# A change to a kernel

A Trainium2 kernel in raw Bass. Each change is traced through the code before it is run; then its result is given, and at the end why.

## The kernel

This version passes the check below. Parts that the changes do not touch are left out, as marked.

~~~python
from contextlib import ExitStack
import numpy as np
import concourse.bass as bass
import concourse.mybir as mybir
F32 = mybir.dt.float32
F32R = mybir.dt.float32r
I32 = mybir.dt.int32
ALU = mybir.AluOpType
ACT = mybir.ActivationFunctionType
AX = mybir.AxisListType
class Buffers:
    pass
B, C, D = 32, 64, 1024
STYLE = 128
P = 128
NPAIR = B // 2
H = D // 2
DOWN_PAIRS, R_PAIRS, E_PAIRS = 3, 4, 4
NE, RANK = 64, 16
KR = NE * RANK
GROUPS = ((0, 384), (384, 768), (768, NE + KR))
ONES, QCOLS = 2, 342
KT = D // P
TAPS = 3
LAYERS = 4
SCALE = 1.0 / float(np.sqrt(C * TAPS ** 2))
# ... lines 27 to 32 left out
def program(nc, t):
    with ExitStack() as outer:
        def sem(name):
            return outer.enter_context(nc.semaphore(name))
        def tensor(stack, name, shape, dt):
            return stack.enter_context(nc.sbuf_tensor(name, shape, dt))
        conv_ps = [outer.enter_context(nc.psum_tensor(f"conv_ps{i}", [P, 512], F32)) for i in range(2)]
        fold_ps = [outer.enter_context(nc.psum_tensor(f"fold_ps{i}", [P, 512], F32)) for i in range(2)]
        prod_ps = [outer.enter_context(nc.psum_tensor(f"prod_ps{i}", [P, 512], F32)) for i in range(2)]
        turn_ps = [outer.enter_context(nc.psum_tensor(f"turn_ps{i}", [P, 512], F32)) for i in range(2)]
# ... lines 43 to 48 left out
        style_tab = tensor(outer, "style_tab", [P, LAYERS, B], F32)
        demod_tab = tensor(outer, "demod_tab", [P, LAYERS, B], F32)
# ... lines 51 to 54 left out
        S = Buffers()
        S.link = sem("link")
        S.edges_clear = sem("edges_clear")
        S.edges_loaded = sem("edges_loaded")
        S.edges_copied = sem("edges_copied")
        S.ident_ready = sem("ident_ready")
        S.eps_ready = sem("eps_ready")
        S.pool_link = sem("pool_link")
        S.style_loaded, S.taps_loaded, S.cols_loaded = sem("style_loaded"), sem("taps_loaded"), sem("cols_loaded")
        S.w1_loaded, S.f3_loaded, S.w2_loaded = sem("w1_loaded"), sem("f3_loaded"), sem("w2_loaded")
        S.down_loaded, S.up_loaded, S.turn_loaded = sem("down_loaded"), sem("up_loaded"), sem("turn_loaded")
        S.down_blurred, S.up_blurred, S.turn_blurred = sem("down_blurred"), sem("up_blurred"), sem("turn_blurred")
        S.hi = {g: sem(f"hi_{g}") for g in ("w1", "f3", "f2", "turn", "w2", "down")}
        S.lo = {g: sem(f"lo_{g}") for g in ("w1", "f3", "f2", "turn", "w2", "down")}
        S.down_ready = sem("down_ready")
        S.scale3_ready = sem("scale3_ready")
        S.a_hi_ready, S.a_lo_ready = sem("a_hi_ready"), sem("a_lo_ready")
        S.style_done = sem("style_done")
        S.style_sq_ready = sem("style_sq_ready")
        S.style_tab_ready = sem("style_tab_ready")
        S.pads_ready = sem("pads_ready")
        S.tiles_cleared = sem("tiles_cleared")
        S.sides_cleared = sem("sides_cleared")
        S.down_wide = sem("down_wide")
        S.three_ready = sem("three_ready")
        S.head_blurred = {g: sem(f"head_blurred_{g}") for g in ("down", "f2", "turn")}
        S.squares_done = sem("squares_done")
        S.tables_ready = sem("tables_ready")
        S.inner_done = sem("inner_done")
        S.inner_ready = sem("inner_ready")
        S.root_ready = sem("root_ready")
        S.bias4_ready = sem("bias4_ready")
        S.edge_ready = sem("edge_ready")
        S.edge_done = sem("edge_done")
        S.edges_done = sem("edges_done")
        S.fold3_done = sem("fold3_done")
        S.fold_in_hi = sem("fold_in_hi")
        S.fold_in_ready = sem("fold_in_ready")
        S.fold3_ready = sem("fold3_ready")
        S.fold2_done = sem("fold2_done")
        S.fold3_hi = sem("fold3_hi")
        S.fold2_ready = sem("fold2_ready")
        S.fold2_lo = sem("fold2_lo")
        S.cond_done = sem("cond_done")
        S.cond_out = sem("cond_out")
        S.fold2_hi = sem("fold2_hi")
        S.xin_loaded0 = sem("xin_loaded0")
        S.xin_loaded1 = sem("xin_loaded1")
        S.layer1_done = sem("layer1_done")
        S.xin_hi = sem("xin_hi")
        S.xin_split = sem("xin_split")
        S.cond_ready = sem("cond_ready")
        S.layer1_scaled = sem("layer1_scaled")
        S.layer1_hi = sem("layer1_hi")
        S.layer1_ready = sem("layer1_ready")
        S.turned = sem("turned")
        S.xt_hi = sem("xt_hi")
        S.xt_ready = sem("xt_ready")
        S.x1_ready = sem("x1_ready")
        S.hidden_done = sem("hidden_done")
        S.gated = sem("gated")
        S.gated_turned = sem("gated_turned")
        S.hgt_ready = sem("hgt_ready")
        S.out_done = sem("out_done")
        S.top_max = sem("top_max")
        S.exp_ready = sem("exp_ready")
        S.hgt_hi = sem("hgt_hi")
        S.tail = sem("tail")
        S.res_loaded = sem("res_loaded")
        S.slot_loaded = [sem(f"slot_loaded{k}") for k in range(SLOTS)]
        S.rowsum_read = sem("rowsum_read")
        S.zeros_added = sem("zeros_added")
        S.biased = sem("biased")
        S.y_ready = sem("y_ready")
        S.x1_stored = sem("x1_stored")
        S.quant_loaded = sem("quant_loaded")
        S.consts_loaded = sem("consts_loaded")
        S.ident_clear = sem("ident_clear")
        S.ones_ready = sem("ones_ready")
        S.y_stored = sem("y_stored")
        S.last_stored = sem("last_stored")
        S.quant_ready = sem("quant_ready")
        S.nibble_ready = sem("nibble_ready")
        S.b_hi_ready = sem("b_hi_ready")
        S.b_lo_ready = sem("b_lo_ready")
        S.a_loaded = [sem(f"a_loaded{k}") for k in range(KT)]
        S.b_loaded = [sem(f"b_loaded{k}") for k in range(KT)]
        x_pairs, out_pairs = t["x"], t["out"]
        def low(out, whole, hi):
            return nc.vector.tensor_tensor(out, whole, hi.bitcast(F32), ALU.subtract)
        link_count = [0]
        def link(v, ins):
            link_count[0] += 1
            ins.then_inc(S.link, 1)
            v.wait_ge(S.link, link_count[0])
        def products(out, stationary, hi, lo, moving_hi, moving_lo):
            n = len(stationary)
            for i, w in enumerate(stationary):
                nc.tensor.matmul(out, hi(w), moving_hi(i), start=(i == 0), stop=False)
                nc.tensor.matmul(out, hi(w), moving_lo(i), start=False, stop=False)
                last = nc.tensor.matmul(out, lo(w), moving_hi(i), start=False, stop=(i == n - 1))
            return last
        def tiles(w):
            return lambda q: w[:, q, :]
        def windows(w):
            return lambda q: w[:, q * C:q * C + P]
# ... lines 161 to 175 stand in the diff
            T = lambda n, s: tensor(stack, f"L{L}_{n}", s, F32)
            s.down_three = T("down_three", [P, 4, C])
            s.down_raw, s.down_sum = T("down_raw", [P, 4, C]), T("down_sum", [P, 2, C])
# ... lines 179 to 185 stand in the diff
            if not L:
                s.three = T("three", [P, P])
            s.turn_raw, s.turn_out, s.turn_in = T("turn_raw", [P, 11, C]), T("turn_out", [P, 8, C]), T("turn_in", [P, 8, C])
        def setup_edges(stack, L, s):
            T = lambda n, s, d=F32: tensor(stack, f"L{L}_{n}", s, d)
            s.w2_raw, s.turn = T("w2_raw", [P, 2 * P]), T("turn", [P, 8, C])
            s.x_edge = T("x_edge", [P, 2, B, 4])
            if not L:
                s.edge = [T("side0", [P, 2, 4, B]), T("side1", [P, 2, 3, B]), T("side2", [P, 2, 4, B])]
                s.scaled, s.turned = T("side_scaled", [P, 2, 3, B]), T("side_turned", [P, 2, 2, 2, B])
                return
            s.w2_hi, s.w2_lo = T("w2_hi", [P, 2, P], F32R), T("w2_lo", [P, 2, P], F32R)
            s.turn_hi, s.turn_lo = T("turn_hi", [P, 4, P], F32R), T("turn_lo", [P, 4, P], F32R)
            s.down_hi, s.down_lo = T("down_hi", [P, 5 * C], F32R), T("down_lo", [P, 5 * C], F32R)
            s.edge, s.edge_hi, s.edge_lo = [None] * 4, [None] * 4, [None] * 4
            for i in range(2):
                n = 4 - i
                s.edge[i], s.edge_hi[i], s.edge_lo[i] = T(f"side{i}", [P, 2, n, B]), T(f"side_hi{i}", [P, 2, n, B], F32R), T(f"side_lo{i}", [P, 2, n, B], F32R)
                s.edge[i + 2], s.edge_hi[i + 2], s.edge_lo[i + 2] = s.edge[i], s.edge_hi[i], s.edge_lo[i]
            s.scaled = T("side_scaled", [P, 2, 3, B])
        mod_b = lambda s, l: s.cols[:, l:l + 1]
        bias_of = lambda s, l: s.cols[:, LAYERS + l:LAYERS + l + 1]
        def first_loads(sp, L, s):
            sp.dma_start(s.head[:, :], t[f"L{L}_head"]).then_inc(S.style_loaded, 16)
            sp.dma_start(s.taps[:, :, :, :], t[f"L{L}_taps"]).then_inc(S.taps_loaded, 16)
            sp.dma_start(s.w1_raw[:, :], t[f"L{L}_w1"]).then_inc(S.w1_loaded, 16)
        def edge_weight_loads(sp, L, s):
            sp.dma_start(s.turn_raw[:, 3:8, :], t[f"L{L}_turn"]).then_inc(S.turn_loaded, 16)
            sp.dma_start(s.w2_raw[:, :], t[f"L{L}_w2"]).then_inc(S.w2_loaded, 16)
        def edge_loads(sp, s, samples):
            src = x_scratch.rearrange("p (two c) (f j) -> c (p two) f j", two=2, f=2)[:, samples, :, :]
            with nc.allow_non_contiguous_dma(reason="a few words of each row"):
                sp.dma_start(s.x_edge[0:C, 0, samples, 0:4], src[:, :, 0, 0:4]).then_inc(S.edges_loaded, 16)
                sp.dma_start(s.x_edge[C:P, 0, samples, 1:4], src[:, :, 1, 0:3]).then_inc(S.edges_loaded, 16)
                sp.dma_start(s.x_edge[0:C, 1, samples, 0:3], src[:, :, 0, H - 3:H]).then_inc(S.edges_loaded, 16)
                sp.dma_start(s.x_edge[C:P, 1, samples, 0:4], src[:, :, 1, H - 4:H]).then_inc(S.edges_loaded, 16)
        EDGES_LOADED = (16, 16 + 4 * 16)
        def edge_copies(v, s, bufs):
            v.wait_ge(S.x1_ready, 2 * NPAIR + 1)
            v.wait_ge(S.edges_clear, 1)
            for two in range(2):
                n = B - 2 + two
                rows = bufs.res[two * C:(two + 1) * C, :].rearrange("c (f j) -> c f j", f=2)
                nc.vector.tensor_copy(s.x_edge[0:C, 0, n, 0:4], rows[:, 0, 0:4])
                nc.vector.tensor_copy(s.x_edge[C:P, 0, n, 1:4], rows[:, 1, 0:3])
                nc.vector.tensor_copy(s.x_edge[0:C, 1, n, 0:3], rows[:, 0, H - 3:H])
                last = nc.vector.tensor_copy(s.x_edge[C:P, 1, n, 0:4], rows[:, 1, H - 4:H])
            last.then_inc(S.edges_copied, 1)
        tables_ps = (turn_ps[0], fold_ps[0])
        inner_ps = (turn_ps[1], fold_ps[0])
        def style_tensor(pe, L, s):
            pe.wait_ge(S.style_loaded, 16 * (L + 1))
            for l in range(LAYERS):
                last = nc.tensor.matmul(tables_ps[L][:, 64 + l * B:64 + (l + 1) * B], s.mod_wT[:, l, :], s.style_T, start=True, stop=True)
# ... lines 240 to 253 stand in the diff
        def tile_group(s, group):
            if group == "w1":
                return flat2(w1_hi), flat2(w1_lo), s.w1_raw[:, :]
            if group == "f3":
                return flat2(fold3_hi), flat2(fold3_lo), s.f3_raw[:, :]
            if group == "f2":
                return fold2_hi[:, :], fold2_lo[:, :], flat2(s.up)
            if group == "w2":
                return flat2(s.w2_hi), flat2(s.w2_lo), s.w2_raw[:, :]
            if group == "turn":
                return flat2(s.turn_hi), flat2(s.turn_lo), flat2(s.turn)
            return s.down_hi[:, :], s.down_lo[:, :], flat2(s.down)
        def tile_hi(L, s, group):
            hi, _, raw = tile_group(s, group)
            scale = SCALE if group in ("w1", "f3", "w2") else 1.0
            nc.scalar.activation(hi, raw, ACT.Identity, scale=scale).then_inc(S.hi[group], 1)
        def raw_lo(v, L, s, group):
            hi, lo, raw = tile_group(s, group)
            v.wait_ge(S.hi[group], L + 1 if group in FOLD_GROUPS else L)
            nc.vector.scalar_tensor_tensor(out=lo, in0=raw, scalar=SCALE, in1=hi.bitcast(F32), op0=ALU.mult, op1=ALU.subtract).then_inc(S.lo[group], 1)
        def blurred_lo(pool, L, s, group):
            hi, lo, blurred = tile_group(s, group)
            pool.wait_ge(S.hi[group], L + 1 if group in FOLD_GROUPS else L)
            nc.gpsimd.tensor_tensor(lo, blurred, hi.bitcast(F32), ALU.subtract).then_inc(S.lo[group], 1)
        def act_down(act, L, s):
            act.wait_ge(S.down_blurred, L)
            nc.scalar.activation(down_T[:, :, :], s.down[:, 1:4, :], ACT.Identity).then_inc(S.down_ready, 1)
        def act_root(act, L, s):
# ... lines 282 to 284 left out
            nc.scalar.activation(s.root[:, :], tables_ps[L][:, 256:256 + LAYERS * B], ACT.Sqrt, bias=eps_col[:, 0:1],
# ... lines 286 to 310 left out
        def head_turn(act, s):
            act.wait_ge(S.head_blurred["turn"], 1)
            blocks = head_ps["turn"][:, :].rearrange("p (h j c) -> p h j c", h=2, j=4)
            for n, two in enumerate((slice(0, 4, 3), slice(2, 0, -1))):
                last = nc.scalar.activation(s.turn[:, 4 * n:4 * n + 4, :].rearrange("p (h j) c -> p h j c", h=2), blocks[:, ::-1, two, :],
# ... lines 316 to 325 left out
        def head_edge_tensor(pe, s, layer):
            sides = lambda ps, j: ps[:, 0:2 * j * B].rearrange("p (s j) -> p s j", s=2)
            part = lambda k, i, j: s.edge[k][:, :, i:i + j, :].rearrange("p s j b -> p s (j b)")
            def sums(out, stationary, moving):
# ... lines 330 to 334 left out
            if layer in (0, 2):
# ... lines 336 to 338 left out
                last = sums(sides(prod_ps[0], 3), [raw[:, i * P:(i + 1) * P] for i in range(2)], [part(layer, i, 3) for i in range(2)])
            elif layer == 1:
                pe.wait_ge(S.turn_blurred, 1)
                w = s.turn[:, :, :].rearrange("p q c -> p (q c)")
                for m in range(2):
                    last = sums(sides(prod_ps[m], 2), [w[:, (2 * m + i) * P:(2 * m + i + 1) * P] for i in range(2)], [part(1, i, 2) for i in range(2)])
            else:
                pe.wait_ge(S.down_wide, 1)
                w = s.down[:, :, :].rearrange("p q c -> p (q c)")
                for side in range(2):
                    last = sums(prod_ps[1][:, side * B:(side + 1) * B], [w[:, q * C:q * C + P] for q in (2 + side, 1 + side, side)],
                                [s.edge[1][:, side, i, :] for i in range(3)])
            last.then_inc(S.edge_done, 1)
        def head_edge_vector(v, s, step):
            V = nc.vector
            lo_half, hi_half = slice(0, C), slice(C, P)
            def wide(tab, like, rows=slice(0, P)):
                return tab[rows, :].unsqueeze(1).broadcast_to([rows.stop - rows.start, like, B])
            six = lambda ap: ap[:, :, :, :].rearrange("p s j b -> p (s j) b")
            blocks = lambda ps, n: ps[:, 0:n * B].rearrange("p (j b) -> p j b", b=B)
            if step == 0:
                v.wait_ge(S.edges_loaded, 16)
                for side in range(2):
                    last = V.tensor_tensor(s.edge[0][:, side, :, :], s.x_edge[:, side, :, :].rearrange("p b j -> p j b"),
                                           wide(style_tab[:, 0, :], 4), ALU.mult)
                last.then_inc(S.edge_ready, 1)
            if step == 1:
# ... lines 366 to 368 left out
                link(v, V.scalar_tensor_tensor(out=six(s.scaled), in0=blocks(prod_ps[0], 6), scalar=SCALE, in1=wide(scale1, 6), op0=ALU.mult, op1=ALU.mult))
                for side, rows, src, dst in ((0, lo_half, slice(0, 3), slice(0, 3)), (0, hi_half, slice(0, 2), slice(1, 3)),
                                             (1, lo_half, slice(1, 3), slice(0, 2)), (1, hi_half, slice(0, 3), slice(0, 3))):
                    last = V.tensor_tensor(s.edge[1][rows, side, dst, :], s.scaled[rows, side, src, :], wide(bias1, src.stop - src.start, rows), ALU.add)
                last.then_inc(S.edge_ready, 1)
            if step == 2:
# ... lines 375 to 377 left out
                link(v, last)
                for m, side, rows, src, dst in ((0, 0, lo_half, slice(0, 2), slice(0, 3, 2)), (0, 0, hi_half, slice(0, 1), slice(2, 3)),
                                                (0, 1, lo_half, slice(1, 2), slice(1, 2)), (0, 1, hi_half, slice(0, 2), slice(1, 4, 2)),
                                                (1, 0, slice(0, P), slice(0, 2), slice(1, 4, 2)), (1, 1, slice(0, P), slice(0, 2), slice(0, 3, 2))):
                    last = V.tensor_tensor(s.edge[2][rows, side, dst, :], s.turned[rows, m, side, src, :], wide(s.bias2, len(range(4)[src]), rows), ALU.add)
                link(v, last)
                V.tensor_tensor(s.edge[2][lo_half, 0, 0, :], s.edge[2][lo_half, 0, 0, :], s.edge2[lo_half, :], ALU.add)
                V.tensor_tensor(s.edge[2][hi_half, 1, 3, :], s.edge[2][hi_half, 1, 3, :], s.edge2[hi_half, :], ALU.add).then_inc(S.edge_ready, 1)
            if step == 3:
                v.wait_ge(S.edge_done, 3)
                link(v, V.scalar_tensor_tensor(out=six(s.scaled), in0=blocks(prod_ps[0], 6), scalar=SCALE, in1=wide(scale3, 6), op0=ALU.mult, op1=ALU.mult))
                V.tensor_tensor(six(s.edge[1]), six(s.scaled), wide(s.bias3, 6), ALU.add).then_inc(S.edge_ready, 1)
            if step == 4:
                v.wait_ge(S.edge_done, 4)
                link(v, V.tensor_tensor(cond_edge[:, :, :], blocks(prod_ps[1], 2), wide(demod_tab[:, 3, :], 2), ALU.mult))
                V.tensor_scalar(cond_edge[:, :, :], cond_edge[:, :, :], bias_of(s, 3), None, ALU.add).then_inc(S.edges_done, 1)
# ... lines 394 to 409 left out
        def blur_down(pool, L, s):
            G = nc.gpsimd
            pool.wait_ge(S.down_loaded, 16 * (L + 1))
            pool_link(pool, G.tensor_scalar(s.down_three[:, :, :], s.down_raw[:, :, :], 3 * SCALE / 8, None, ALU.mult))
            pool_link(pool, G.tensor_scalar(s.down_raw[:, :, :], s.down_raw[:, :, :], SCALE / 8, None, ALU.mult))
            G.tensor_tensor(s.down[:, 1:4:2, :], s.down_three[:, 0:4:3, :], s.down_raw[:, 1:3, :], ALU.add)
            pool_link(pool, G.tensor_tensor(s.down_sum[:, :, :], s.down_three[:, 1:3, :], s.down_raw[:, 0:4:3, :], ALU.add))
            G.tensor_tensor(s.down[:, 2, :], s.down_sum[:, 0, :], s.down_sum[:, 1, :], ALU.add).then_inc(S.down_blurred, 1)
        def blur_up(pool, L, s):
            G = nc.gpsimd
            pool.wait_ge(S.up_loaded, 16 * (L + 1))
            pool_link(pool, G.tensor_scalar(s.up[:, 1:5, :], s.up[:, 1:5, :], SCALE / 4, None, ALU.mult))
            G.tensor_tensor(s.up_sum[:, 0, :], s.up[:, 3, :], s.up[:, 1, :], ALU.add)
            pool_link(pool, G.tensor_tensor(s.up_sum[:, 1, :], s.up[:, 2, :], s.up[:, 4, :], ALU.add))
            pool_link(pool, G.tensor_scalar(s.up_sum[:, :, :], s.up_sum[:, :, :], 3.0, None, ALU.mult))
            G.tensor_tensor(s.up[:, 2:4, :], s.up_sum[:, :, :], s.up[:, 2:4, :], ALU.add).then_inc(S.up_blurred, 1)
        def blur_turn(pool, L, s):
            G = nc.gpsimd
            pool.wait_ge(S.turn_loaded, 16 * (L + 1))
            pool_link(pool, G.tensor_scalar(s.turn_raw[:, 3:8, :], s.turn_raw[:, 3:8, :], SCALE / 4, None, ALU.mult))
            z = lambda shift: s.turn_raw[:, 3 - shift:11 - shift, :]
            G.tensor_tensor(s.turn_out[:, :, :], z(0), z(3), ALU.add)
            pool_link(pool, G.tensor_tensor(s.turn_in[:, :, :], z(1), z(2), ALU.add))
            pool_link(pool, G.tensor_scalar(s.turn_in[:, :, :], s.turn_in[:, :, :], 3.0, None, ALU.mult))
            for tile, (first, second) in enumerate(TURN_TILES):
                two = slice(first, second + 1, second - first) if second > first else slice(first, second - 1 if second else None, second - first)
                last = G.tensor_tensor(s.turn[:, 2 * tile:2 * tile + 2, :], s.turn_in[:, two, :], s.turn_out[:, two, :], ALU.add)
            last.then_inc(S.turn_blurred, 1)
        def sums_vector(v, L, s):
# ... lines 439 to 453 stand in the diff
            v.wait_ge(S.cols_loaded, 16 * (L + 1))
            for l in range(LAYERS):
# ... lines 456 to 462 stand in the diff
            v.wait_ge(S.root_ready, n)
            demod = demod_tab[:, :, :].rearrange("o l b -> o (l b)")
            V.tensor_scalar(s.var[:, :], tables_ps[L][:, 256:256 + LAYERS * B], SCALE * SCALE, EPS, ALU.mult, ALU.add)
            link(v, V.reciprocal(demod, s.root[:, :]))
            link(v, V.tensor_tensor(s.newton[:, :], demod, demod, ALU.mult))
            link(v, V.tensor_tensor(s.newton[:, :], s.newton[:, :], s.var[:, :], ALU.mult))
            link(v, V.tensor_scalar(s.newton[:, :], s.newton[:, :], -0.5, 1.5, ALU.mult, ALU.add))
            link(v, V.tensor_tensor(demod, demod, s.newton[:, :], ALU.mult))
            st, de = (lambda l: style_tab[:, l, :]), (lambda l: demod_tab[:, l, :])
            bi = lambda l: bias_of(s, l)
            V.tensor_tensor(scale3[:, :], de(2), st(3), ALU.mult).then_inc(S.scale3_ready, 1)
            V.tensor_tensor(scale1[:, :], de(0), de(1), ALU.mult)
            V.tensor_scalar(bias1[:, :], de(1), bi(0), None, ALU.mult)
            V.tensor_tensor(scale2[:, :], st(1), st(2), ALU.mult).then_inc(S.tables_ready, 1)
            if L:
                bias_vector(v, L, s)
        def bias_vector(v, L, s):
            V = nc.vector
            st = lambda l: style_tab[:, l, :]
            bi = lambda l: bias_of(s, l)
            V.tensor_scalar(s.bias2[:, :], st(2), bi(1), 2.0, ALU.mult, ALU.mult).then_inc(S.inner_ready, 1)
            V.tensor_scalar(s.edge2[:, :], st(2), bi(1), -0.25, ALU.mult, ALU.mult)
            link(v, V.tensor_scalar(s.bias3[:, :], st(3), bi(2), None, ALU.mult))
        def inner_vector(v, L, s, step):
            V = nc.vector
            v.wait_ge(S.inner_done, 2 * L + step + 1)
            if step == 0:
                link(v, V.tensor_tensor(s.inner[:, :], inner_ps[L][:, 0:B], scale3[:, :], ALU.mult))
                V.scalar_tensor_tensor(out=s.inner[:, :], in0=s.inner[:, :], scalar=SCALE, in1=s.bias3[:, :], op0=ALU.mult, op1=ALU.add).then_inc(S.inner_ready, 1)
            else:
                link(v, V.scalar_tensor_tensor(out=bias4[:, :], in0=inner_ps[L][:, B:2 * B], scalar=SCALE, in1=demod_tab[:, 3, :], op0=ALU.mult, op1=ALU.mult))
                V.tensor_scalar(bias4[:, :], bias4[:, :], bias_of(s, 3), None, ALU.add).then_inc(S.bias4_ready, 1)
# ... lines 495 to 512 left out
        def edge_vector(v, L, s, step):
            V = nc.vector
            lo_half, hi_half = slice(0, C), slice(C, P)
            def wide(tab, like, rows=slice(0, P)):
                return tab[rows, :].unsqueeze(1).broadcast_to([rows.stop - rows.start, like, B])
            def parts(k):
                everything = lambda w: w[k][:, :, :, :].rearrange("p s j b -> p (s j b)")
                link(v, V.tensor_copy(everything(s.edge_hi), everything(s.edge)))
                low(everything(s.edge_lo), everything(s.edge), everything(s.edge_hi)).then_inc(S.edge_ready, 1)
            if step == 0:
# ... lines 523 to 527 left out
                for side in range(2):
                    last = V.tensor_tensor(s.edge[0][:, side, :, :], s.x_edge[:, side, :, :].rearrange("p b j -> p j b"),
                                           wide(style_tab[:, 0, :], 4), ALU.mult)
                link(v, last)
                parts(0)
            if step == 1:
                v.wait_ge(S.edge_done, 4 * L + 1)
                link(v, V.tensor_tensor(s.scaled[:, :, :, :].rearrange("p s j b -> p (s j) b"), prod_ps[0][:, 0:6 * B].rearrange("p (j b) -> p j b", b=B),
                                        wide(scale1, 6), ALU.mult))
                for side, rows, src, dst in ((0, lo_half, slice(0, 3), slice(0, 3)), (0, hi_half, slice(0, 2), slice(1, 3)),
                                             (1, lo_half, slice(1, 3), slice(0, 2)), (1, hi_half, slice(0, 3), slice(0, 3))):
                    last = V.tensor_tensor(s.edge[1][rows, side, dst, :], s.scaled[rows, side, src, :], wide(bias1, src.stop - src.start, rows), ALU.add)
                link(v, last)
                parts(1)
            if step == 2:
                v.wait_ge(S.edge_done, 4 * L + 2)
                link(v, V.memset(s.edge[2][:, :, :, :], 0.0))
                for m in range(2):
# ... lines 546 to 548 left out
                    link(v, last)
                    moves = [((0, lo_half, slice(0, 2), slice(0, 3, 2)), (0, hi_half, slice(0, 1), slice(2, 3)),
                              (1, lo_half, slice(1, 2), slice(1, 2)), (1, hi_half, slice(0, 2), slice(1, 4, 2))),
                             ((0, slice(0, P), slice(0, 2), slice(1, 4, 2)), (1, slice(0, P), slice(0, 2), slice(0, 3, 2)))][m]
                    for side, rows, src, dst in moves:
                        last = V.tensor_tensor(s.edge[2][rows, side, dst, :], s.scaled[rows, side, src, :], wide(s.bias2, src.stop - src.start, rows), ALU.add)
                    link(v, last)
                V.tensor_tensor(s.edge[2][lo_half, 0, 0, :], s.edge[2][lo_half, 0, 0, :], s.edge2[lo_half, :], ALU.add)
                link(v, V.tensor_tensor(s.edge[2][hi_half, 1, 3, :], s.edge[2][hi_half, 1, 3, :], s.edge2[hi_half, :], ALU.add))
                parts(2)
            if step == 3:
                v.wait_ge(S.edge_done, 4 * L + 3)
                six = lambda ap: ap[:, :, :, :].rearrange("p s j b -> p (s j) b")
                link(v, V.tensor_tensor(six(s.scaled), prod_ps[0][:, 0:6 * B].rearrange("p (j b) -> p j b", b=B), wide(scale3, 6), ALU.mult))
                link(v, V.tensor_tensor(six(s.edge[3]), six(s.scaled), wide(s.bias3, 6), ALU.add))
                parts(3)
            if step == 4:
                v.wait_ge(S.edge_done, 4 * L + 4)
                link(v, V.tensor_tensor(cond_edge[:, :, :], prod_ps[1][:, 0:2 * B].rearrange("p (s b) -> p s b", s=2), wide(demod_tab[:, 3, :], 2), ALU.mult))
                V.tensor_scalar(cond_edge[:, :, :], cond_edge[:, :, :], bias_of(s, 3), None, ALU.add).then_inc(S.edges_done, 1)
# ... lines 569 to 571 left out
        def conv_buffers(b):
            T = lambda n, s, d=F32R: tensor(outer, n, s, d)
            b.x_hi, b.x_lo = [T(f"x_hi{a}", [P, H + 1]) for a in range(2)], [T(f"x_lo{a}", [P, H + 1]) for a in range(2)]
            b.h_hi, b.h_lo = [T(f"h_hi{a}", [P, H + 3]) for a in range(2)], [T(f"h_lo{a}", [P, H + 3]) for a in range(2)]
            with ExitStack() as stage:
                setup_down(stage, 1, set1)
            b.v_hi, b.v_lo = T("v_hi", [P, DOWN_PAIRS, 2, C]), T("v_lo", [P, DOWN_PAIRS, 2, C])
            with ExitStack() as stage:
                setup_up(stage, 1, set1)
            b.r_hi, b.r_lo = T("r_hi", [P, R_PAIRS, 2, C]), T("r_lo", [P, R_PAIRS, 2, C])
            b.e_hi, b.e_lo = T("e_hi", [P, E_PAIRS, 2, P]), T("e_lo", [P, E_PAIRS, 2, P])
# ... lines 583 to 665 left out
        def act_split(act, c, a, bufs, first=False):
# ... lines 667 to 672 left out
            nc.scalar.activation(bufs.x_hi[a][:, :], x_in[a][:, :], ACT.Identity, scale=at(style_tab[:, 0, :], c, a, bufs)).then_inc(S.xin_hi, 1)
        def dve_split(v, c, a, bufs, first=False):
# ... lines 675 to 678 left out
            sc = at(style_tab[:, 0, :], c, a, bufs)
# ... lines 680 to 709 left out
        def act_cond(act, c, a, bufs):
            act.wait_ge(S.cond_done, 2 * c + a + 1)
            act.nop(nofuse=True)
            nc.scalar.activation(bufs.cond[:, a, 1:H - 1], conv_ps[a][:, 1:H - 1], ACT.Identity, bias=at(bias4, c, a, bufs),
                                 scale=at(demod_tab[:, LAYERS - 1, :], c, a, bufs)).then_inc(S.cond_out, 1)
# ... lines 715 to 727 left out
        def pe_turn(pe, f, bufs, packed):
            for a in range(2):
                pe.wait_ge(S.cond_ready, 2 * f + a + 1)
                for j in range(4):
                    cols = slice(j, H, 4) if packed else slice(j * P, (j + 1) * P)
                    last = nc.tensor.transpose(turn_ps[a][:, j * P:(j + 1) * P], bufs.cond[:, a, cols], ident[:, :])
# ... lines 734 to 745 left out
        def pe_hidden_hi(pe, f, chunk, end, bufs):
# ... lines 747 to 749 left out
            for k in range(chunk, end):
                pe.wait_ge(S.a_hi_ready, k + 1)
                for n in range(3):
                    cols = slice(*GROUPS[n])
                    for w in (bufs.xt_hi, bufs.xt_lo):
                        nc.tensor.matmul(hidden_ps[n][:, 0:cols.stop - cols.start], w[:, k, :], bufs.a_hi[:, k, cols],
                                         start=(k == 0 and w is bufs.xt_hi), stop=False)
        def pe_hidden_lo(pe, f, n, bufs):
            cols = slice(*GROUPS[n])
            out = hidden_ps[n][:, 0:cols.stop - cols.start]
            for k in range(KT):
                if n == 0:
                    pe.wait_ge(S.a_lo_ready, k + 1)
                last = nc.tensor.matmul(out, bufs.xt_hi[:, k, :], bufs.a_lo[:, k, cols], start=False, stop=(k == KT - 1))
            last.then_inc(S.hidden_done, 1)
        def pe_hidden(pe, f, n, bufs):
# ... lines 766 to 768 left out
            cols = slice(*GROUPS[n])
            out = hidden_ps[n][:, 0:cols.stop - cols.start]
            for k in range(KT):
                nc.tensor.matmul(out, bufs.xt_hi[:, k, :], bufs.a_hi[:, k, cols], start=(k == 0), stop=False)
                nc.tensor.matmul(out, bufs.xt_hi[:, k, :], bufs.a_lo[:, k, cols], start=False, stop=False)
                last = nc.tensor.matmul(out, bufs.xt_lo[:, k, :], bufs.a_hi[:, k, cols], start=False, stop=(k == KT - 1))
# ... lines 775 to 781 left out
        def pe_adapter_out_hi(pe, f, bufs, n):
            pe.wait_ge(S.hgt_ready, 2 * f + 2)
            cols = slice(n * 512, (n + 1) * 512)
            for k in range(KT):
                if n == 0:
                    pe.wait_ge(S.b_hi_ready, k + 1)
                for w in (bufs.xt_hi, bufs.xt_lo):
                    nc.tensor.matmul(prod_ps[n][:, :], w[:, k, :], bufs.b_hi[:, k, cols], start=(k == 0 and w is bufs.xt_hi), stop=False)
        def pe_adapter_out_lo(pe, f, bufs, n):
            cols = slice(n * 512, (n + 1) * 512)
            for k in range(KT):
                if n == 0:
                    pe.wait_ge(S.b_lo_ready, k + 1)
                last = nc.tensor.matmul(prod_ps[n][:, :], bufs.xt_hi[:, k, :], bufs.b_lo[:, k, cols], start=False, stop=(k == KT - 1))
            last.then_inc(S.out_done, 1)
        def pe_adapter_out(pe, f, bufs, n):
            pe.wait_ge(S.hgt_ready, 2 * f + 2)
            cols = slice(n * 512, (n + 1) * 512)
            for k in range(KT):
                nc.tensor.matmul(prod_ps[n][:, :], bufs.xt_hi[:, k, :], bufs.b_hi[:, k, cols], start=(k == 0), stop=False)
                nc.tensor.matmul(prod_ps[n][:, :], bufs.xt_hi[:, k, :], bufs.b_lo[:, k, cols], start=False, stop=False)
                last = nc.tensor.matmul(prod_ps[n][:, :], bufs.xt_lo[:, k, :], bufs.b_hi[:, k, cols], start=False, stop=(k == KT - 1))
# ... lines 804 to 813 left out
        def dve_route(v, f, bufs):
            V = nc.vector
            n = [0]
            def step(ins):
# ... lines 818 to 822 left out
            step(V.tensor_copy(bufs.scores[:, :], hidden_ps[0][:, 0:NE]))
            step(V.max(bufs.top[:, 0:8], bufs.scores[:, :]))
            V.tensor_scalar(bufs.neg_max[:, :], bufs.top[:, 0:1], -1.0, None, ALU.mult).then_inc(S.top_max, 1)
            step(V.match_replace(bufs.rest[:, :], bufs.top[:, 0:8], bufs.scores[:, :], LOWEST))
            step(V.max(bufs.top[:, 8:16], bufs.rest[:, :]))
            step(V.match_replace(bufs.rest2[:, :], bufs.top[:, 8:16], bufs.rest[:, :], LOWEST))
            step(V.tensor_tensor(bufs.chosen[:, :], bufs.rest2[:, :], bufs.scores[:, :], ALU.is_lt))
            v.wait_ge(S.exp_ready, f + 1)
            step(V.tensor_tensor(bufs.gate[:, :], bufs.gate_exp[:, :], bufs.chosen[:, :], ALU.mult))
            step(V.tensor_reduce(bufs.norm[:, 0:1], bufs.gate[:, :], AX.X, ALU.add))
            step(V.reciprocal(bufs.norm[:, 1:2], bufs.norm[:, 0:1]))
            V.tensor_scalar(bufs.norm[:, 2:3], bufs.norm[:, 1:2], LORA_SCALE, None, ALU.mult)
        def dve_gate(v, f, n, bufs):
            v.wait_ge(S.hidden_done, 3 * f + n + 1)
            by_rank = lambda ap: ap.rearrange("p (r k) -> p r k", k=NE)
            first, end = max(GROUPS[n][0], NE), GROUPS[n][1]
            shift = GROUPS[n][0]
            nc.vector.tensor_tensor(by_rank(bufs.gated[:, first - NE:end - NE]), by_rank(hidden_ps[n][:, first - shift:end - shift]),
                                    bufs.gate[:, :].unsqueeze(1).broadcast_to([P, (end - first) // NE, NE]), ALU.mult).then_inc(S.gated, 1)
# ... lines 842 to 846 left out
        def dve_first_residual(v, f, bufs):
            v.wait_ge(S.res_loaded, 16 * (f + 1))
            for n in range(2):
                cols = slice(n * 512, (n + 1) * 512)
                v.wait_ge(S.out_done, 2 * f + n + 1)
                nc.vector.scalar_tensor_tensor(out=bufs.res[:, cols], in0=prod_ps[n][:, :], scalar=bufs.norm[:, 2:3], in1=bufs.res[:, cols],
                                               op0=ALU.mult, op1=ALU.add).then_inc(S.x1_ready, 1)
        def evicted(f, n=0):
            return 2 * NPAIR + 3 * (f - NPAIR) + n + 1
        def pe_quant(pe, f, n, bufs, apart=False):
# ... lines 857 to 860 left out
            cols = slice(n * QCOLS, (n + 1) * QCOLS)
            out = (conv_ps[0] if apart and n == 2 else hidden_ps[n])[:, 0:QCOLS]
            for k in range(KT):
                nc.tensor.matmul(out, bufs.xt_hi[:, k, :], bufs.quant[:, k, cols], start=(k == 0), stop=False)
                last = nc.tensor.matmul(out, bufs.xt_lo[:, k, :], bufs.quant[:, k, cols], start=False, stop=(k == KT - 1))
            last.then_inc(S.out_done, 1)
        def dve_second_residual(v, f, bufs, apart=False, last=False):
            g = f - NPAIR
            thirds = [slice(max(n * QCOLS, ONES) - ONES, (n + 1) * QCOLS - ONES) for n in range(3)]
# ... lines 870 to 872 left out
            for n, cols in enumerate(thirds):
# ... lines 874 to 876 left out
                nc.vector.tensor_tensor(bufs.scaled[:, cols], ps[:, QCOLS - (cols.stop - cols.start):QCOLS], bufs.scales[:, cols], ALU.mult).then_inc(S.x1_ready, 1)
                if n == 0:
                    v.wait_ge(S.rowsum_read, g + 2)
                    nc.vector.scalar_tensor_tensor(out=bufs.res[:, :], in0=bufs.zeros[:, :], scalar=bufs.neg_sum[:, 0:1], in1=bufs.res[:, :],
                                                   op0=ALU.mult, op1=ALU.add).then_inc(S.zeros_added, 1)
                    if last:
                        v.wait_ge(S.zeros_added, g + 1)
                if last:
                    v.wait_ge(S.x1_ready, evicted(f, n + 1))
                    nc.vector.tensor_tensor(bufs.res[:, cols], bufs.res[:, cols], bufs.scaled[:, cols], ALU.add).then_inc(S.y_ready, 1)
            if not last:
                v.wait_ge(S.zeros_added, g + 1)
                v.wait_ge(S.x1_ready, evicted(f, 3))
                nc.vector.tensor_tensor(bufs.res[:, :], bufs.res[:, :], bufs.scaled[:, :], ALU.add).then_inc(S.y_ready, 1)
        set0, set1 = Buffers(), Buffers()
# ... lines 892 to 944 left out
        def act_chunks(act, first, end, loaded, raw, hi, ready):
            for k in range(first, end):
                act.wait_ge(loaded[k], 16)
                nc.scalar.activation(hi[:, k, :], raw[:, k, :], ACT.Identity).then_inc(ready, 1)
        def act_a(act, first, end):
            act_chunks(act, first, end, S.a_loaded, a_raw, buf0.a_hi, S.a_hi_ready)
        def act_b(act, first, end):
            act_chunks(act, first, end, S.b_loaded, b_raw, buf0.b_hi, S.b_hi_ready)
        def dve_a(v, first, end):
            for k in range(first, end):
                v.wait_ge(S.a_hi_ready, k + 1)
                low(buf0.a_lo[:, k, :], a_raw[:, k, :], buf0.a_hi[:, k, :]).then_inc(S.a_lo_ready, 1)
        def dve_b(v, first, end):
            for k in range(first, end):
                v.wait_ge(S.b_hi_ready, k + 1)
                low(buf0.b_lo[:, k, :], b_raw[:, k, :], buf0.b_hi[:, k, :]).then_inc(S.b_lo_ready, 1)
        def dve_nibbles(v, first, end):
            for k in range(first, end):
# ... lines 963 to 965 left out
        def act_nibbles(act, first, end):
            for k in range(first, end):
                act.wait_ge(S.nibble_ready, k + 1)
                nc.scalar.activation(quant[:, k, ONES:], nibble[k % 2][:, :], ACT.Identity).then_inc(S.quant_ready, 1)
        def sp_sample(sp, pair, a):
            rows = pair[a * C:(a + 1) * C, :]
            done = (S.xin_loaded0, S.xin_loaded1)[a]
            sp.dma_start(x_in[a][0:C, 0:H], rows[:, 0:H]).then_inc(done, 16)
            sp.dma_start(x_in[a][C:P, 1:H + 1], rows[:, H:D]).then_inc(done, 16)
# ... lines 975 to 979 left out
        def _(sp):
            sp.dma_start(set0.head[:, :], t["L0_head"]).then_inc(S.style_loaded, 16)
            sp.dma_start(set0.taps[:, :, :, :], t["L0_taps"]).then_inc(S.taps_loaded, 16)
            sp.dma_start(set0.cols[:, :], t["L0_cols"]).then_inc(S.cols_loaded, 16)
# ... lines 984 to 1005 left out
            sp.dma_start(set1.cols[:, :], t["L1_cols"]).then_inc(S.cols_loaded, 16)
# ... lines 1007 to 1023 left out
            edge_loads(sp, set1, slice(0, B - 2))
# ... lines 1025 to 1033 left out
            for n in range(3):
                cols = slice(max(n * QCOLS, ONES) - ONES, (n + 1) * QCOLS - ONES)
                sp.wait_ge(S.y_ready, NPAIR + n)
                sp.dma_start(out_pairs[NPAIR - 1][:, cols], buf1[(END - 1) % SLOTS].res[:, cols]).then_inc(S.last_stored, 16)
            sp.wait_ge(S.last_stored, 48)
        @block.gpsimd
        def _(pool):
# ... lines 1041 to 1077 left out
            def add_bias(slot, loads):
                b = buf1[slot]
                pool.wait_ge(S.slot_loaded[slot], 16 * loads)
                nc.gpsimd.tensor_tensor(b.res[:, :], b.res[:, :], b.bias[:, :], ALU.add).then_inc(S.biased, 1)
# ... lines 1082 to 1405 left out
                act_fold2(act, c, bufs)
                if not last:
                    split(c + 1, bufs)
                    act_fold_start(act, c + 1, bufs)
                for a in range(2):
                    act_cond(act, c, a, bufs)
                    act_ends(act, c, a, bufs)
                    if last and a == 0:
                        act_turn(act, i + 1, slot(i + 1))
            loops = (END - FIRST - 1 - AHEAD) // SLOTS
            with act.Fori(0, loops - 1) as n:
                for j in range(SLOTS):
                    second_step(SLOTS * n + (FIRST + 1 + j), buf1[(FIRST + 1 + j) % SLOTS])
            for j in range(SLOTS):
                f = FIRST + 1 + SLOTS * (loops - 1) + j
                second_step(f, slot(f), last=(j == SLOTS - 1))
            for f in range(END - AHEAD + 1, END):
                act_turn(act, f, slot(f))
        @block.vector
        def _(v):
            v.sem_inc(S.x1_ready, 1)
            v.sem_inc(S.rowsum_read, 1)
            for a in range(2):
                nc.vector.memset(x_in[a][0:C, H:H + 1], 0.0)
                pads = nc.vector.memset(x_in[a][C:P, 0:1], 0.0)
            pads.then_inc(S.pads_ready, 1)
            def split(c, bufs, first=False):
# ... lines 1433 to 1438 stand in the diff
            nc.vector.memset(set0.down[:, 0:5:4, :], 0.0).then_inc(S.sides_cleared, 1)
            sums_vector(v, 0, set0)
            style_vector(v, 0, set0)
            head_edge_vector(v, set0, 0)
            raw_lo(v, 0, set0, "w1")
            tap_sums_vector(v, set0)
            dve_split(v, 0, 0, buf0, True)
            raw_lo(v, 0, set0, "f3")
            tables_vector(v, 0, set0)
            dve_fold_start(v, 0, buf0)
            dve_split(v, 0, 1, buf0, True)
            bias_vector(v, 0, set0)
            head_lo(v, set0)
            head_edge_vector(v, set0, 1)
            dve_fold3(v, 0, buf0)
            dve_layer1(v, 0, 0, buf0)
            inner_vector(v, 0, set0, 0)
            dve_fold2(v, 0, buf0)
            inner_vector(v, 0, set0, 1)
            head_edge_vector(v, set0, 2)
            dve_layer1(v, 0, 1, buf0)
            head_edge_vector(v, set0, 3)
            split(1, buf0)
            dve_a(v, 0, 1)
            head_edge_vector(v, set0, 4)
            dve_fold_start(v, 1, buf0)
            def first_step(i, first=False, conv=buf0):
# ... lines 1466 to 1580 left out
                dve_second_residual(v, i, bufs)
                if last:
                    dve_turn(v, i + 1, slot(i + 1))
            loops = (END - FIRST - 1 - AHEAD) // SLOTS
            with v.Fori(0, loops - 1) as n:
                for j in range(SLOTS):
                    second_step(SLOTS * n + (FIRST + 1 + j), buf1[(FIRST + 1 + j) % SLOTS])
            for j in range(SLOTS):
                f = FIRST + 1 + SLOTS * (loops - 1) + j
                second_step(f, slot(f), last=(j == SLOTS - 1))
            f = END - AHEAD
            dve_turn(v, f + 1, slot(f + 1))
            dve_second_residual(v, f, slot(f), True)
            dve_turn(v, f + 2, slot(f + 2))
            dve_second_residual(v, f + 1, slot(f + 1), True)
            dve_second_residual(v, f + 2, slot(f + 2), True, last=True)
def polyphase(a):
    return np.concatenate([a[..., 0::2], a[..., 1::2]], axis=-1)
def shifted(w, offsets):
    return np.stack([w[:, :, k] if 0 <= k < TAPS else np.zeros_like(w[:, :, 0]) for k in offsets])
def level_arrays(cond, w, biases, mod_w, mod_b):
    halves = lambda make: np.concatenate([make(0), make(1)], axis=0)
    twice = lambda m: np.concatenate([m, m], axis=-1)
    head = np.concatenate([cond.T] + [twice(mod_w[l].T) for l in range(LAYERS)], axis=1)
    cols = np.concatenate([twice(mod_b).T, twice(biases).T], axis=1)
    by_in = lambda l, offsets: shifted(w[l], offsets).transpose(2, 0, 1)
    by_out = lambda l, offsets: shifted(w[l], offsets).transpose(1, 0, 2)
# ... lines 1608 to 1614 stand in the diff
        "down": halves(lambda j: by_in(3, [m - 3 + j for m in (5, 4, 3, 2)])),
        "turn": halves(lambda g: by_out(1, [m - 2 + 2 * g for m in range(5)])),
    }
def lay_out(inputs):
    a = {k: np.asarray(v) for k, v in inputs.items()}
    x = polyphase(a["x"])
    out = {"x": x.reshape(NPAIR, P, D)}
    even, odd, pad = x[:, :, 0:H], x[:, :, H:D], np.zeros_like(x[:, :, 0:1])
    sides = lambda first, last: np.stack([np.concatenate(first, axis=2), np.concatenate(last, axis=2)], axis=1).transpose(2, 1, 0, 3)
    out["x_edge"] = np.concatenate([sides([even[:, :, 0:4]], [even[:, :, H - 3:H], pad]),
                                    sides([pad, odd[:, :, 0:3]], [odd[:, :, H - 4:H]])], axis=0)
    for L in range(2):
        g = [a[f"L{L}_cond_{n}"] for n in ("weights", "biases", "mod_w", "mod_b")]
        out.update({f"L{L}_{n}": v for n, v in level_arrays(a["cond_512"], *g).items()})
    rows = lambda m: m.reshape(m.shape[0], KT // 2, P, 2).transpose(2, 1, 3, 0).reshape(P, KT, m.shape[0])
    out["adapter_in"] = np.concatenate([rows(a["L0_ffn_Wr"]), rows(a["L0_ffn_A"].transpose(1, 0, 2).reshape(KR, D))], axis=2)
    b = polyphase(a["L0_ffn_B"].transpose(0, 2, 1))
    out["adapter_out"] = b.reshape(NE, KT, 2, D).transpose(2, 0, 1, 3).reshape(P, KT, D)
    out["L1_ffn_qweight"] = polyphase(a["L1_ffn_qweight"])
    for n in ("scales", "zeros", "bias"):
        out[f"L1_ffn_{n}"] = polyphase(a[f"L1_ffn_{n}"].reshape(1, D))
    return out
def kernel(**inputs):
    import concourse.bacc as bacc
    from concourse.bass_utils import run_bass_kernel_spmd
    nc = bacc.Bacc("TRN2", target_bir_lowering=False, num_devices=1)
    arrays, tensors = {}, {}
# ... lines 1642 to 1648 left out
    y = result.results[0]["out_x"].reshape(B, C, 2, H)
    return np.ascontiguousarray(y.transpose(0, 1, 3, 2)).reshape(B, C, D)
~~~

## The check

Each version is built for the chip and then run in the instruction-level simulator with its race detector on. The run must end, and the outputs must be finite and agree with the reference within bounds. A version can fail by a data race, a semaphore race, a deadlock, NaN or inf, wrong values, a read of memory that it has not written, or a refusal by the build. The simulator fills memory that was never written with NaN and refuses most reads of bytes that still belong to an earlier tile.

## Change 1, to the kernel above

~~~diff
--- before.py
+++ after.py
@@ -161,15 +161,15 @@
         def setup_inputs(stack, L, s):
             T = lambda n, s: tensor(stack, f"L{L}_{n}", s, F32)
             s.level = L
-            s.head, s.taps = T("head", [STYLE, B + LAYERS * 2 * C]), T("taps", [C, LAYERS, C, TAPS])
+            s.head, s.taps = T("head", [STYLE, B + LAYERS * 2 * C]), T("taps", [P, LAYERS // 2, C, TAPS])
             s.w1_raw, s.f3_raw = [T(n, [P, 2 * P]) for n in ("w1_raw", "f3_raw")]
-            s.squares = s.taps if L else T("squares", [C, LAYERS, C, TAPS])
+            s.squares = s.taps if L else T("squares", [P, LAYERS // 2, C, TAPS])
             s.style_T = s.head[:, 0:B]
             s.mod_wT = s.head[:, B:].rearrange("k (l m) -> k l m", l=LAYERS)
         def setup_kept(stack, L, s):
             T = lambda n, s: tensor(stack, f"L{L}_{n}", s, F32)
             s.cols = T("cols", [P, 2 * LAYERS])
-            s.wsum_T = T("wsum_T", [C, LAYERS + 2, 2, C])
+            s.wsum_T = T("wsum_T", [P, LAYERS, 2, C])
             s.bias2, s.edge2, s.bias3, s.inner = T("bias2", [P, B]), T("edge2", [P, B]), T("bias3", [P, B]), T("inner", [P, B])
             s.down = T("down", [P, 5, C])
         def setup_down(stack, L, s):
@@ -179,7 +179,7 @@
         def setup_up(stack, L, s):
             T = lambda n, s: tensor(stack, f"L{L}_{n}", s, F32)
             s.up_sum, s.up = T("up_sum", [P, 2, C]), T("up", [P, 6, C])
-            s.style_sq = T("style_sq", [P, LAYERS, B])
+            s.style_sq = T("style_sq", [P, 2, 2, B])
             s.var, s.root, s.newton = T("var", [P, LAYERS * B]), T("root", [P, LAYERS * B]), T("newton", [P, LAYERS * B])
         def setup_turn(stack, L, s):
             T = lambda n, s: tensor(stack, f"L{L}_{n}", s, F32)
@@ -240,14 +240,14 @@
             last.then_inc(S.style_done, 1)
         def squares_tensor(pe, L, s):
             pe.wait_ge(S.style_sq_ready, L + 1)
-            for l in range(LAYERS):
-                last = nc.tensor.matmul(tables_ps[L][:, 256 + l * B:256 + (l + 1) * B], s.wsum_T[:, l].rearrange("i two o -> i (two o)"),
-                                        s.style_sq[0:C, l, :], start=True, stop=True)
+            sums = tables_ps[L][:, 256:256 + LAYERS * B].rearrange("p (h l b) -> p h l b", h=2, l=2)
+            for l in range(2):
+                last = nc.tensor.matmul(sums[:, :, l, :], s.wsum_T[:, l].rearrange("i two o -> i (two o)"), s.style_sq[:, l, :, :], start=True, stop=True)
             last.then_inc(S.squares_done, 1)
         def inner_tensor(pe, L, s, step):
             pe.wait_ge(S.inner_ready, 2 * L + step + 1)
-            nc.tensor.matmul(inner_ps[L][:, step * B:(step + 1) * B], s.wsum_T[:, LAYERS + step].rearrange("i two o -> i (two o)"),
-                             (s.bias2, s.inner)[step][0:C, :], start=True, stop=True).then_inc(S.inner_done, 1)
+            nc.tensor.matmul(inner_ps[L][:, step * B:(step + 1) * B], s.wsum_T[C:P, 2 + step].rearrange("i two o -> i (two o)"),
+                             (s.bias2, s.inner)[step][C:P, :], start=True, stop=True).then_inc(S.inner_done, 1)
         FOLD_GROUPS = ("w1", "f3", "f2")
         TURN_TILES = ((4, 7), (0, 3), (6, 5), (2, 1))
         flat2 = lambda w: w[:, :, :].rearrange("p q m -> p (q m)")
@@ -439,15 +439,16 @@
             V = nc.vector
             v.wait_ge(S.taps_loaded, 16 * (L + 1))
             if L:
-                link(v, V.tensor_reduce(s.wsum_T[:, LAYERS:, 0, :], s.taps[:, 2:4, :, :], AX.X, ALU.add))
+                link(v, V.tensor_reduce(s.wsum_T[C:P, 2:4, 0, :], s.taps[C:P, :, :, :], AX.X, ALU.add))
             link(v, V.tensor_tensor(s.squares[:, :, :, :], s.taps[:, :, :, :], s.taps[:, :, :, :], ALU.mult))
-            link(v, V.tensor_reduce(s.wsum_T[:, 0:LAYERS, 0, :], s.squares[:, :, :, :], AX.X, ALU.add))
-            end = LAYERS + 2 if L else LAYERS
-            V.tensor_copy(s.wsum_T[:, 0:end, 1, :], s.wsum_T[:, 0:end, 0, :])
+            link(v, V.tensor_reduce(s.wsum_T[:, 0:2, 0, :], s.squares[:, :, :, :], AX.X, ALU.add))
+            V.tensor_copy(s.wsum_T[:, 0:2, 1, :], s.wsum_T[:, 0:2, 0, :])
+            if L:
+                V.tensor_copy(s.wsum_T[C:P, 2:4, 1, :], s.wsum_T[C:P, 2:4, 0, :])
         def tap_sums_vector(v, s):
             V = nc.vector
-            link(v, V.tensor_reduce(s.wsum_T[:, LAYERS:, 0, :], s.taps[:, 2:4, :, :], AX.X, ALU.add))
-            V.tensor_copy(s.wsum_T[:, LAYERS:, 1, :], s.wsum_T[:, LAYERS:, 0, :])
+            link(v, V.tensor_reduce(s.wsum_T[C:P, 2:4, 0, :], s.taps[C:P, :, :, :], AX.X, ALU.add))
+            V.tensor_copy(s.wsum_T[C:P, 2:4, 1, :], s.wsum_T[C:P, 2:4, 0, :])
         def style_vector(v, L, s):
             V = nc.vector
             v.wait_ge(S.style_done, L + 1)
@@ -456,7 +457,15 @@
                 last = V.tensor_scalar(style_tab[:, l, :], tables_ps[L][:, 64 + l * B:64 + (l + 1) * B], mod_b(s, l), None, ALU.add)
             link(v, last)
             v.sem_inc(S.style_tab_ready, 1)
-            V.tensor_tensor(s.style_sq[:, :, :], style_tab[:, :, :], style_tab[:, :, :], ALU.mult).then_inc(S.style_sq_ready, 1)
+            if L:
+                clear_squares(s)
+            for h in range(2):
+                rows, own = slice(h * C, (h + 1) * C), style_tab[h * C:(h + 1) * C, 2 * h:2 * h + 2, :]
+                last = V.tensor_tensor(s.style_sq[rows, :, h, :], own, own, ALU.mult)
+            last.then_inc(S.style_sq_ready, 1)
+        def clear_squares(s):
+            for h in range(2):
+                nc.vector.memset(s.style_sq[h * C:(h + 1) * C, :, 1 - h, :], 0.0)
         def tables_vector(v, L, s):
             n = L + 1
             V = nc.vector
@@ -1433,6 +1442,7 @@
                 for a in range(2):
                     dve_split(v, c, a, bufs, first)
             dve_pads(v, conv)
+            clear_squares(set0)
             nc.vector.memset(set0.edge[1][C:P, 0, 0, :], 0.0)
             nc.vector.memset(set0.edge[1][0:C, 1, 2, :], 0.0)
             nc.vector.memset(set0.edge[2][:, :, :, :], 0.0)
@@ -1608,7 +1618,7 @@
     flat = lambda a: a.reshape(P, -1)
     same = lambda l: flat(halves(lambda j: by_in(l, [1 + 2 * q - f - j for q in range(2) for f in range(2)])))
     return {
-        "head": head, "cols": cols, "taps": w.transpose(2, 0, 1, 3),
+        "head": head, "cols": cols, "taps": w.reshape(2, 2, C, C, TAPS).transpose(0, 3, 1, 2, 4).reshape(P, 2, C, TAPS),
         "w1": same(0), "w2": same(2),
         "f3": flat(halves(lambda g: by_out(2, [2 * n + f - g for n in range(2) for f in range(2)]))),
         "up": halves(lambda j: by_in(1, [m - 3 + j for m in (2, 4, 3, 5)])),
~~~

### Trace

1. The hunks, in order.
 - setup_inputs: `taps` and `squares` go from `[C, 4, C, 3]` to `[P, 2, C, 3]`.
 - setup_kept: `wsum_T` goes from `[C, 6, 2, C]` to `[P, 4, 2, C]`.
 - setup_up: `style_sq` goes from `[P, 4, B]` to `[P, 2, 2, B]`.
 - squares_tensor: four K=64 matmuls become two K=128 matmuls into columns 256..383 of `tables_ps[L]`.
 - inner_tensor: operands move to partitions 64..127, slot `2 + step`.
 - sums_vector and tap_sums_vector: new slices of the same steps.
 - style_vector: one square becomes two half-row squares; `clear_squares` is new and runs inside it for L=1.
 - block.vector: `clear_squares(set0)` after `dve_pads`.
 - level_arrays: the host layout of `taps`.

2. Host layout. Before, `w.transpose(2, 0, 1, 3)` gave (in, layer, out, tap), so w is (layer, out, in, tap). `w.reshape(2, 2, C, C, TAPS)` is (h, l, out, in, tap) with layer = 2h + l. `transpose(0, 3, 1, 2, 4)` gives (h, in, l, out, tap), reshaped to 128 x 2 x 64 x 3. Partition 64h + i holds layers 2h and 2h+1 for input i. The load `sp.dma_start(s.taps[:, :, :, :], t[f"L{L}_taps"])` has matching shapes, provided the unprinted declaration takes the array's shape.

3. Tap sums. The old code reduced `s.taps[:, 2:4]` into slots 4 and 5. The new code reduces `s.taps[C:P, :, :, :]`, layers 2 and 3, into `wsum_T[C:P, 2:4, 0, :]`, with output shape 64 x 2 x 64. Step 0 of inner_tensor wants layer 2 and reads slot 2; step 1 wants layer 3 and reads slot 3. The indices agree.

4. For L=1, `s.squares` is `s.taps`. Could the square overwrite taps before the sum reads them? The sum is issued first inside `link(v, ...)`, which waits for its completion before the in-place square. The square is linked, then the reduce over all 128 partitions is linked, then the copies read plane 0. Both copies read linked data. The second copy's source, `wsum_T[C:P, 2:4, 0, :]`, was written by the first linked reduce. For L=0, `squares` is a separate tensor, so `taps` still holds raw taps when tap_sums_vector runs.

5. Squares product. `s.style_sq[rows, :, h, :]` takes `style_tab[h*C:(h+1)*C, 2*h:2*h+2, :]`, shape 64 x 2 x 32 on both sides. Is the upper half of style_tab the same channels? `twice(mod_w[l].T)` and `twice(mod_b)` duplicate channels onto partitions 64..127, so yes.
 For l=0, h=1: the contraction over 128 partitions has zeros on 0..63 and layer 2's squares on 64..127, against `wsum_T[64+i, 0]`, the layer-2 sum of squares. The result lands at 256 + 2*32 = 320, the old position of layer 2. For l=1, h=0: layer 1 at 288. For l=1, h=1: layer 3 at 352. act_root's span 256..383 is filled in the old order.

6. Are the zeros really there? The unused quadrants are rows 0..63 with h=1 and rows 64..127 with h=0. `clear_squares` writes `[h*C:(h+1)*C, :, 1 - h, :]`, exactly those. No element of the moving operand is left unwritten, so NaN times weight cannot occur. The memsets and the squares cover disjoint bytes, so no write order between them is needed.

7. The PE waits on style_sq_ready, carried only by the h=1 square. Do the h=0 square, the memsets and the wsum copies precede it? They are earlier on the VectorE queue, which the Trainium skill's PSUM page calls strict FIFO. Visibility to the same engine's next operation is a separate hazard, and no later VectorE instruction printed here reads these bytes. For L=0 several linked operations also follow the memsets, ahead of the squares. The L=1 copies in sums_vector are followed by style_vector's link when that call order holds; the L=1 call is in unprinted lines.

8. The two matmuls each set start=True in one bank. The second clears has_written bits for the bank, not data, and neither accumulates; they write disjoint 32-column runs: 256..287 and 320..351, then 288..319 and 352..383. Output and moving operand are both 128 x 2 x 32. The stationary operand is 128 x 128 in F32. Legal.

9. The inner matmul reads stationary and moving operands both from partition 64, K=64. The row tile follows from the start partition, and 64 is an allowed one; both operands agree. `bias2` and `inner` are computed over all P rows from duplicated tables, so rows 64..127 hold the same channels. Could a different row tile write the same bank at once? Both inner steps use the same row tile, and step 1 waits for inner_ready, which VectorE increments after consuming step 0. The printed style and squares products are now K=128, which uses every row group.

10. WAR on wsum_T at L=0: tap_sums_vector writes slots 2..3, bytes 1024..2047 of a row, while the PE may read slots 0..1, bytes 0..1023. Disjoint. Slot 2..3's second plane is copied before bias_vector's `inner_ready` increment, with tables_vector's links between.

11. VectorE operand rules: each half-row square has both inputs as the same slice, one quadrant, and output at partition 0 or 64. Memset and reduce at partition 64 over 64 partitions are fine.

12. Space and overlays. `taps` goes from 3072 to 1536 bytes per partition, `squares` likewise, `wsum_T` from 3072 to 2048, and `style_sq` stays at 512. Every size falls or holds, so the total cannot grow. Offsets inside staged sets shift down. In setup_inputs, `w1_raw` and `f3_raw` of set1 move 1536 bytes, and what later occupies or earlier held those bytes is set in unprinted lines. This is a place where a new aliasing race could arise. The early `clear_squares(set0)` writes bytes which style_vector also writes shortly after, at the head of the kernel, so a conflicting earlier owner has no printed evidence. For L=1 the memset sits at the same queue point as the old full write, over the same 512 bytes.

13. Weighing. Algebra and initialisation close on printed lines; shapes and ordering do too, but for the unprinted declaration of step 2 and the unprinted L=1 call order of step 7. The riskiest new access is the K=128 read of the zero quadrants of `style_sq`, closed by `memset(s.style_sq[h * C:(h + 1) * C, :, 1 - h, :], 0.0)` ahead of the increment. Shifted overlays remain as residual risk. A pass is forecast.

Verdict before the run: it passes the check (chance of passing: 85 in 100).

### Result

The version passed the check. It also gave the right result on a Trainium2 chip.

## Why change 1 passed

A near version failed with a data race:

~~~text
PsumBankConflict: PSUM bank conflict (core 0): PE WRITE(turn_ps0) and the earlier PE WRITE(turn_ps0) both use PSUM bank 6, partitions 0-31, and nothing orders them: the earlier instruction is PE instruction #12 and engine PE is only synchronized with PE instructions through #4. PSUM collision: two Tensor Engine matmuls from different row tiles (stationary operands at SBUF partitions 0 and 64, tiling mode 64x128) write the same PSUM bank quadrant (partitions 0-127 and 0-127) without ordering. The PE array runs different row tiles of one tiling mode concurrently; on trn2 this is NRT error 1004 (PSUM_COLLISION) at 4 or more fp32 columns per matmul and silently wrong sums at 1-2 columns.
[cut]
~~~

From that version to this one:

~~~diff
--- before.py
+++ after.py
@@ -180,5 +180,5 @@
             T = lambda n, s: tensor(stack, f"L{L}_{n}", s, F32)
             s.up_sum, s.up = T("up_sum", [P, 2, C]), T("up", [P, 6, C])
-            s.style_sq = T("style_sq", [P, LAYERS, B])
+            s.style_sq = T("style_sq", [P, 2, 2, B])
             s.var, s.root, s.newton = T("var", [P, LAYERS * B]), T("root", [P, LAYERS * B]), T("newton", [P, LAYERS * B])
         def setup_turn(stack, L, s):
@@ -241,8 +241,7 @@
         def squares_tensor(pe, L, s):
             pe.wait_ge(S.style_sq_ready, L + 1)
-            for l in range(LAYERS):
-                rows = slice(l // 2 * C, (l // 2 + 1) * C)
-                last = nc.tensor.matmul(tables_ps[L][:, 256 + l * B:256 + (l + 1) * B], s.wsum_T[rows, l % 2].rearrange("i two o -> i (two o)"),
-                                        s.style_sq[rows, l, :], start=True, stop=True)
+            sums = tables_ps[L][:, 256:256 + LAYERS * B].rearrange("p (h l b) -> p h l b", h=2, l=2)
+            for l in range(2):
+                last = nc.tensor.matmul(sums[:, :, l, :], s.wsum_T[:, l].rearrange("i two o -> i (two o)"), s.style_sq[:, l, :, :], start=True, stop=True)
             last.then_inc(S.squares_done, 1)
         def inner_tensor(pe, L, s, step):
@@ -459,5 +458,13 @@
             link(v, last)
             v.sem_inc(S.style_tab_ready, 1)
-            V.tensor_tensor(s.style_sq[:, :, :], style_tab[:, :, :], style_tab[:, :, :], ALU.mult).then_inc(S.style_sq_ready, 1)
+            if L:
+                clear_squares(s)
+            for h in range(2):
+                rows, own = slice(h * C, (h + 1) * C), style_tab[h * C:(h + 1) * C, 2 * h:2 * h + 2, :]
+                last = V.tensor_tensor(s.style_sq[rows, :, h, :], own, own, ALU.mult)
+            last.then_inc(S.style_sq_ready, 1)
+        def clear_squares(s):
+            for h in range(2):
+                nc.vector.memset(s.style_sq[h * C:(h + 1) * C, :, 1 - h, :], 0.0)
         def tables_vector(v, L, s):
             n = L + 1
@@ -1436,4 +1443,5 @@
                     dve_split(v, c, a, bufs, first)
             dve_pads(v, conv)
+            clear_squares(set0)
             nc.vector.memset(set0.edge[1][C:P, 0, 0, :], 0.0)
             nc.vector.memset(set0.edge[1][0:C, 1, 2, :], 0.0)
~~~

The place most easily broken is the row-tile position of the squares products. The new `taps` layout puts layers 0 and 1 on partitions 0 to 63 and layers 2 and 3 on 64 to 127. The near version followed it with `rows = slice(l // 2 * C, (l // 2 + 1) * C)`. That gave four K=64 matmuls, two with stationary operands at partition 0 and two at 64, all into `tables_ps[L]`, which for L=0 is `turn_ps[0]`. The message names that bank and "stationary operands at SBUF partitions 0 and 64"; the instruction pair is likely the l=1 to l=2 step.

The rule comes from the message and from the Trainium skill's PSUM page: two TensorE writes from different row tiles of one tiling mode may not reach one bank and quadrant unordered. Queue order is not enough.

Here `s.wsum_T[:, l]` with `s.style_sq[:, l, :, :]` contracts over all 128 partitions, so no second row tile exists among the squares. The two halves stay separate because `clear_squares` zeroes `[h * C:(h + 1) * C, :, 1 - h, :]`, and the squares fill the other quadrants. The remaining K=64 products, in `inner_tensor`, all start at partition 64. For L=1 they share `fold_ps[0]` with the squares, but their `inner_ready` follows `root_ready` on VectorE. What `act_root` waits for is in left-out lines, likely `squares_done`.

The trace in hindsight. The forecast was right. Steps 5, 6 and 8 carry the algebra and initialisation. Step 9 touches the deciding point, that K=128 "uses every row group", but the weighing ranks the zero quadrants first instead.

Step 12 is false twice. It says the early clear writes "bytes which style_vector also writes shortly after": for L=0 the squares write only the other quadrants, as step 6 itself says. It also says the L=1 memset covers "the same 512 bytes": the memsets cover 256 bytes per partition and the squares the other 256.

Step 7 leans on queue order and an unprinted L=1 call order. Steps 2 and 12 rest on left-out declarations and overlays; the run found no fault there.

To carry over. When a layout change moves some matmul operands of K=64 to partition 64, list every product that writes the same PSUM bank and quadrant and check that those of one tiling mode share one row tile, span all 128 rows, or are ordered by a wait or an explicit drain. If K=128 is used to join them, check that the unused quadrants of the moving operand are zeroed.
